# A change to a kernel

A Trainium2 kernel in raw Bass. Each change is traced through the code before it is run; then its result is given, and at the end why.

## The inputs

The reference program's inputs, by name, type and shape:

~~~text
x: float32 [8, 256, 512]
ctx_2048: float32 [8, 256, 512]
L0_xattn_gamma: float32 []
L0_ffn_gate_up_packed: int32 [2816, 64]
L0_ffn_gate_up_scales: float16 [4, 2816]
L0_ffn_down_packed: int32 [512, 176]
L0_ffn_down_scales: float16 [11, 512]
L1_xattn_Wq: float32 [512, 512]
L1_xattn_bq: float32 [512]
L1_xattn_Wkv: float32 [512, 1024]
L1_xattn_bkv: float32 [1024]
L1_xattn_Wp: float32 [512, 512]
L1_xattn_bp: float32 [512]
L1_ffn_w1: float32 [2048, 512]
L1_ffn_b1: float32 [2048]
L1_ffn_w2: float32 [512, 2048]
L1_ffn_b2: float32 [512]
~~~

## The kernel

This version passes the check below. Parts that the changes do not touch are left out, as marked.

~~~python
from contextlib import ExitStack
import concourse.bass as bass
from concourse import mybir
F32 = mybir.dt.float32
F16 = mybir.dt.float16
# ... lines 6 to 11 stand in the diff
P = 128
B, SEQ, DM = 8, 256, 512
TOK = B * SEQ
NT = TOK // P
CH = DM // P
D0 = 32
HT = P // D0
H1, D1 = 16, 32
FI = 1408
FG = FI // P
FF = 2048
FC = FF // P
TC = 512
NTC = TOK // TC
TPC = TC // P
WS = 8
WP = FF * DM // P // WS
LN_EPS = 1e-5
RMS_EPS = 1e-6
Q_EPS = 1e-8
ROUND = 1.5 * 2.0 ** 23
SIGN_AND_VALUE = 0x81C00000 - 2 ** 32
# ... lines 34 to 39 stand in the diff
class Counter:
    def __init__(self, eng, sem, base=0):
        self.eng, self.sem, self.base, self.n = eng, sem, base, 0
    def count(self, ins):
        ins.then_inc(self.sem, 1)
        self.n += 1
        return self.base + self.n
    def link(self, ins):
        self.eng.wait_ge(self.sem, self.count(ins))
def wait(eng, sem, n):
    if not isinstance(n, int) or n > 0:
        eng.wait_ge(sem, n)
def wait_before(eng, sem, n, passed):
    wait(eng, sem, n)
# ... lines 54 to 59 left out
def newton(v, own, ve, y, t):
    own.link(v.tensor_tensor(t, y, y, ALU.mult))
    own.link(v.tensor_tensor(t, t, ve, ALU.mult))
    own.link(v.tensor_scalar(t, t, -0.5, 1.5, ALU.mult, ALU.add))
    own.link(v.tensor_tensor(y, y, t, ALU.mult))
def inverse_root(v, own, ve, y, t):
    own.link(v.tensor_scalar(y.bitcast(I32), ve.bitcast(I32), 1, None, ALU.logical_shift_right))
    own.link(v.tensor_scalar(y.bitcast(I32), y.bitcast(I32), -1.0, ROOT_GUESS, ALU.mult, ALU.add))
    for _ in range(3):
        newton(v, own, ve, y, t)
def normaliser(v, own, env):
# ... lines 71 to 74 left out
    own.link(v.tensor_scalar(ve[:, :], mv[:, :, 1], LN_EPS, None, ALU.add))
    inverse_root(v, own, ve[:, :], rstd[:, :], tmp[:, :])
def build(nc, x_in, ctx_in, ctxT_in, gamma_in, gu_in, gus_in, dn_in, dns_in, wq_in, bq_in, wkv_in,
          bkv_in, wp_in, bp_in, w1_in, b1_in, w2_in, b2_in, out):
    with ExitStack() as ctx:
        def sb(name, shape, dt):
            return ctx.enter_context(nc.sbuf_tensor(name, shape, dt))
# ... lines 82 to 91 left out
        env["part"], env["shift"] = sb("part", [P, 1], I32), sb("shift", [P, 1], I32)
        constants(env, gamma_in)
        ffn = ctx.enter_context(ExitStack())
        env["raw_gu"] = ffn.enter_context(nc.sbuf_tensor("raw_gu", [P, CH, 2 * FI], I32))
        env["w_gu"] = ffn.enter_context(nc.sbuf_tensor("w_gu", [P, CH, 2 * FI], F16))
# ... lines 97 to 100 left out
        env["KT"] = sb("KT", [P, H1, TOK], BF16)
# ... lines 102 to 107 left out
            env["V"] = asb("V", [P, H1, NT, D1], BF16)
# ... lines 109 to 111 left out
            env["q_scale"] = asb("q_scale", [P, NT * H1], F32)
            queries(env, wq_in, bq_in)
            env["e_sum"] = asb("e_sum", [P, NT * H1 * 2], F32)
# ... lines 115 to 117 left out
def constants(env, gamma_in):
    nc, gamma = env["nc"], env["gamma"]
    with ExitStack() as ctx:
# ... lines 121 to 124 left out
        block = ctx.enter_context(nc.Block())
        @block.vector
        def _(v):
            v.wait_ge(numbered, 1)
            v.tensor_scalar(shift[:, :], part[:, :], 7, 2, ALU.bitwise_and,
                            ALU.logical_shift_left).then_inc(numbered, 1)
            v.wait_ge(numbered, 2)
            v.tensor_scalar(shift[:, :], shift[:, :], 28, None, ALU.bitwise_xor)
        @block.sync
        def _(sp):
            sp.dma_start(gamma[:, :], gamma_in.partition_broadcast(P)).then_inc(g_loaded, 16)
            sp.wait_ge(g_loaded, 16)
        @block.gpsimd
        def _(pool):
            pool.iota(part[:, :], pattern=[[0, 1]], base=0, channel_multiplier=1).then_inc(numbered, 1)
            pool.memset(env["ones_f"][:, :], 1.0)
            pool.memset(env["id_f"][:, :], 0.0).then_inc(blank, 1)
            pool.memset(env["id_b"][:, :], 0.0).then_inc(blank, 1)
            pool.wait_ge(blank, 2)
            for m in (env["id_f"], env["id_b"]):
                pool.affine_select(out=m[:, :], in_=m[:, :], compare_op=ALU.not_equal, fill=1.0, base=0,
                                   pattern=[[-1, P]], channel_multiplier=1)
def mix_rows(env, x_in, ctx_in, ctxT_in, gu_in):
# ... lines 148 to 150 left out
    NU = HT * LC
    with ExitStack() as ctx:
        def sb(name, shape, dt):
            return ctx.enter_context(nc.sbuf_tensor(name, shape, dt))
        def pb(name, shape, dt):
            return ctx.enter_context(nc.psum_tensor(name, shape, dt))
        def sem(name):
            return ctx.enter_context(nc.semaphore(name))
# ... lines 159 to 179 left out
        prob = sb("prob", [P, 4, DM], F32)
        weighed = [sb(f"weighed{i}", [P, DM], F32) for i in range(2)]
        e_sums = [sb(f"e_sums{i}", [P, DM], F32) for i in range(2)]
        rinv = sb("rinv", [P, DM], F32)
        psS = [pb(f"psS{i}", [P, DM], F32) for i in range(2)]
        psT = [pb(f"psT{i}", [P, DM], F32) for i in range(2)]
        psO = [pb(f"psO{i}", [P, DM], F32) for i in range(2)]
        psM = pb("psM", [3, NU, P], BF16)
# ... lines 188 to 195 left out
        scored, maxed = sem("m_scored"), sem("m_maxed")
        parts_ready, turned, mrow_ready = sem("m_parts"), sem("m_turned"), sem("m_mrow")
        tscored, exped, pv_done = sem("m_tscored"), sem("m_exped"), sem("m_pv_done")
        o_read, inverted, mixed_s, added = sem("m_o_read"), sem("m_inverted"), sem("m_mixed"), sem("m_added")
        block = ctx.enter_context(nc.Block())
# ... lines 201 to 203 left out
        def _(sp):
# ... lines 205 to 235 left out
        def _(pool):
# ... lines 237 to 249 left out
            def keys(j, b):
# ... lines 251 to 254 left out
            def finish(j, b):
                pool.wait_ge(inverted, HT * (j + 1))
                pool.tensor_tensor(weighed[b][:, :], weighed[b][:, :], rinv[:, :], ALU.mult).then_inc(mixed_s, 1)
                wait_before(pool, mixed_s, j + 1, pool_passed)
                xt = flat(x_sb[:, :, :])[:, bass.ds(j * DM, DM)]
                pool.tensor_tensor(xt, xt, weighed[b][:, :], ALU.add).then_inc(added, 1)
# ... lines 261 to 273 left out
        def _(act):
            def roots(j):
# ... lines 276 to 278 left out
                act.activation(ys[:, :], lnv[:, :], ACT.Exp, scale=-0.5).then_inc(ys_ready, 1)
            def exp(j, n):
# ... lines 281 to 283 left out
                act.activation(prob[:, n % 4, :], psT[n % 2][:, :], ACT.Exp,
                               scale=float(D0) ** -0.5).then_inc(exped, 1)
            def high_keys(j, b):
                act.wait_ge(c_in_s[b], 32 * (j - b) + 64)
                wait(act, k_sub_ready, j)
                act.activation(k_hi[:, :, :], cs[b][:, :, :], ACT.Copy).then_inc(k_own, 1)
            def mask_keys(j):
                act.wait_ge(k_own, j + 1)
                wait(act, k_ready, j)
                act.activation(k_sub[:, :, :], k_hi[:, :, :], ACT.Copy, scale=k_lo[:, :]).then_inc(k_sub_ready, 1)
            def collect(j, b, h):
# ... lines 295 to 298 left out
                act.activation(weighed[b][h * D0:(h + 1) * D0, :], psO[h % 2][h * D0:(h + 1) * D0, :],
                               ACT.Copy, scale=gamma[h * D0:(h + 1) * D0, :]).then_inc(o_read, 1)
                act.activation(e_sums[b][h * D0:(h + 1) * D0, :], psO[h % 2][other:other + D0, :],
                               ACT.Copy).then_inc(o_read, 1)
# ... lines 303 to 327 left out
        def _(v):
# ... lines 329 to 430 left out
        def _(pe):
            def score(j, b, n):
                h, c = n // LC, n % LC
                g = NU * j + n
                if n == 0:
                    pe.wait_ge(q_ready, j + 1)
                    pe.wait_ge(k_ready, j + 1)
                wait(pe, maxed, g - 1)
                pe.matmul(psS[n % 2][:, :], qs[b][:, h, c * P:(c + 1) * P], ks[b][:, h, :],
                          start=True, stop=True).then_inc(scored, 1)
# ... lines 441 to 451 left out
            def weigh(j, b, n):
                h, c = n // LC, n % LC
                if n == 0:
                    pe.wait_ge(v_in_s[b], 32 * (j - b) + 64)
                pe.wait_ge(exped, NU * j + n + 1)
                if c == 0:
                    wait(pe, o_read, 2 * (HT * j + h - 1))
                pe.matmul(psO[h % 2][:, :], vs[b][:, c, h, :], prob[:, n % 4, :],
                          start=(c == 0), stop=(c == LC - 1)).then_inc(pv_done, 1)
# ... lines 461 to 493 left out
def gated_ffn(env, gus_in, dn_in, dns_in):
    nc, x_sb, id_f, mv, rstd = (env[n] for n in ("nc", "x_sb", "id_f", "mv", "rstd"))
    with ExitStack() as ctx:
        def sb(name, shape, dt):
            return ctx.enter_context(nc.sbuf_tensor(name, shape, dt))
        def pb(name, shape, dt):
            return ctx.enter_context(nc.psum_tensor(name, shape, dt))
        def sem(name):
            return ctx.enter_context(nc.semaphore(name))
# ... lines 503 to 513 left out
        junk = sb("g_junk", [P, DM], BF16)
# ... lines 515 to 523 left out
        block = ctx.enter_context(nc.Block())
# ... lines 525 to 531 left out
        def _(sp):
            sp.dma_start(gu_half[:, :, :], gus_in).then_inc(scales_loaded, 16)
            sp.dma_start(raw_dn[:, :, :], dn_in.rearrange("(g p) n -> p g n", p=P)).then_inc(dn_loaded, 16)
            sp.dma_start(flat(dn_scale[:, :, :]), dns_in.partition_broadcast(P)).then_inc(dn_loaded, 16)
        @block.gpsimd
        def _(pool):
            def turn(t, last=False):
                for p in range(FG):
                    m = FG * t + p
                    for i in SIDES:
                        a, b = part_sum[0][i][p % 3], part_sum[1][i][p % 3]
                        pool.wait_ge(folded, 4 * m + 2 * i + 2)
                        pool.tensor_tensor(a[:, :], a[:, :], b[:, :], ALU.add).then_inc(totalled, 1)
            over_chunks(pool, turn)
        @block.vector
        def _(v):
            def normalise(t, k):
                wait(v, turned, TPC * t - TPC + 1 + k)
                at = t * TPC + k
                v.tensor_scalar(xn[k][:, :], flat(x_sb[:, :, :])[:, bass.ds(at * DM, DM)],
                                flat(mv[:, :, :])[:, bass.ds(2 * at, 1)], rstd[:, bass.ds(at, 1)],
                                ALU.subtract, ALU.mult).then_inc(xn_ready, 1)
# ... lines 554 to 558 left out
            def unpack_down():
# ... lines 560 to 565 left out
                v.scalar_tensor_tensor(out=words.bitcast(F32), in0=words.bitcast(F32), scalar=2.0 ** 126,
                                       in1=flat(dn_scale[:, :, :]), op0=ALU.mult,
                                       op1=ALU.mult).then_inc(dn_steps, 1)
            def hidden(t, p):
# ... lines 570 to 573 left out
                v.tensor_tensor(hT[:, p, :], part_sum[0][0][p % 3][:, :], part_sum[0][1][p % 3][:, :],
                                ALU.mult).then_inc(h_ready, 1)
# ... lines 576 to 580 left out
            def finish(t, k):
                xt = flat(x_sb[:, :, :])[:, bass.ds((t * TPC + k) * DM, DM)]
                v.scalar_tensor_tensor(out=xt, in0=y[k][:, :], scalar=root[:, k:k + 1], in1=xt,
                                       op0=ALU.mult, op1=ALU.add).then_inc(added, 1)
            def after(t, k):
                at = t * TPC + k
                wait_before(v, added, at + 1, dve_passed)
                v.bn_stats(flat(env["stats"][:, :, :])[:, bass.ds(at * 6, 6)],
                           flat(x_sb[:, :, :])[:, bass.ds(at * DM, DM)]).then_inc(after_s, 1)
            def turn(t, first=False, last=False):
                for p in range(FG):
                    n = 2 * (FG * t + p)
                    for i in SIDES:
                        for g in (2, 3):
# ... lines 595 to 597 left out
                            v.scalar_tensor_tensor(out=acc[:, :], in0=psG[g][:, :],
                                                   scalar=gu_scale[:, i * FG + p, g:g + 1], in1=acc[:, :],
                                                   op0=ALU.mult, op1=ALU.add).then_inc(folded, 1)
# ... lines 601 to 634 left out
        def _(act):
            def high_part(t, k):
                act.wait_ge(turned, TPC * t + k + 1)
                if k == 0:
                    wait(act, grouped, 2 * CH * FG * t)
                act.activation(xT[0][:, :, k * P:(k + 1) * P], psX[k % 2][:, :, :],
                               ACT.Copy).then_inc(hi_ready, 1)
# ... lines 642 to 645 left out
            def turn(t, last=False):
                for p in range(FG):
# ... lines 648 to 650 left out
                    for i in SIDES:
                        for g in (0, 1):
                            act.wait_ge(grouped, CH * (n + i) + g + 1)
                            act.activation(part_sum[g][i][p % 3][:, :], psG[g][:, :], ACT.Copy,
                                           scale=gu_scale[:, i * FG + p, g:g + 1]).then_inc(scaled, 1)
# ... lines 656 to 658 left out
                for k in range(TPC):
# ... lines 660 to 662 left out
                    act.activation(y[k][:, :], psY[k % 2][:, :], ACT.Copy).then_inc(squared, 1)
                    wait(act, squared, 2 * (TPC * t + k))
                    act.activation(junk[:, :], psY[k % 2][:, :], ACT.Square,
                                   accum_out=square[:, k:k + 1]).then_inc(squared, 1)
# ... lines 667 to 674 left out
        def _(pe):
            def transpose(t, k):
# ... lines 677 to 680 left out
                last.then_inc(turned, 1)
            def turn(t, first=False, last=False):
# ... lines 683 to 695 left out
                for k in range(TPC):
                    wait(pe, squared, 2 * (TPC * t + k - 1))
                    for f in range(FG):
                        mm = pe.matmul(psY[k % 2][:, :], hT[:, f, k * P:(k + 1) * P], w_dn[:, f, :],
                                       start=(f == 0), stop=(f == FG - 1))
                    mm.then_inc(y_done, 1)
# ... lines 702 to 710 left out
def keys_values(env, ctxT_in, wkv_in, bkv_in):
    nc, KT, V, v_scale, id_f, id_b = (env[n] for n in ("nc", "KT", "V", "v_scale", "id_f", "id_b"))
    with ExitStack() as ctx:
        def sb(name, shape, dt):
            return ctx.enter_context(nc.sbuf_tensor(name, shape, dt))
        def pb(name, shape, dt):
            return ctx.enter_context(nc.psum_tensor(name, shape, dt))
        def sem(name):
            return ctx.enter_context(nc.semaphore(name))
        w = sb("k_w", [P, CH, 2 * DM], F32)
        bias = sb("k_bias", [P, 2 * DM], F32)
# ... lines 722 to 726 left out
        parts = [sb(f"k_parts{i}", [P, H1, 4, D1], BF16) for i in range(2)]
        scale, inv = sb("k_scale", [P, H1], F32), sb("k_inv", [P, H1], F32)
# ... lines 729 to 734 left out
        psK = pb("k_psK", [P, DM], F32)
        psV = pb("k_psV", [P, DM], F32)
        psT = [pb(f"k_psT{i}", [P, H1, P], BF16) for i in range(2)]
        psA = pb("k_psA", [P, CH, P], F32)
# ... lines 739 to 742 left out
        sp_passed, act_passed, dve_passed = (sem(f"k_{n}_passed") for n in ("sp", "act", "dve"))
        (k_done, v_done, k_read, v_read, khat_ready, hi_ready, parts_ready, turned, kt_ready,
         own_s, abs_ready, abs_turned, diag_ready, spread, v_ready) = (sem(f"k_{n}") for n in (
             "k_done", "v_done", "k_read", "v_read", "khat_s", "hi", "parts_s", "turned", "kt",
             "own", "abs", "abs_turned", "diag_s", "spread", "v_s"))
        block = ctx.enter_context(nc.Block())
        heads = (P, H1, D1)
        @block.sync
        def _(sp):
            def fetch(t, b):
                wait_before(sp, v_done, t - 1, sp_passed)
                src = ctxT_in[:, bass.ds(t * P, P)].rearrange("(c p) n -> p c n", p=P)
                sp.dma_start(cT[b][:, :, :], src).then_inc(c_in[b], 16)
            fetch(0, 0)
            sp.dma_start(w[:, :, 0:DM], wkv_in[:, 0:DM].rearrange("(c p) n -> p c n", p=P)).then_inc(w_in, 16)
            sp.dma_start(w[:, :, DM:], wkv_in[:, DM:].rearrange("(c p) n -> p c n", p=P)).then_inc(wv_in, 16)
            sp.dma_start(bias[:, :], bkv_in.partition_broadcast(P)).then_inc(b_in, 16)
            fetch(1, 1)
            in_pairs(sp, fetch, 2, NT)
        @block.gpsimd
        def _(pool):
            for b in range(2):
                pool.memset(parts[b][:, :, 3, :], 0.0).then_inc(blank, 1)
            pool.wait_ge(row_ready, 1)
            for t in range(1, NT, 2):
                pool.tensor_tensor(vf[:, t, :], vf[:, t, :], inv_row[:, :], ALU.mult).then_inc(pool_scaled, 1)
        @block.scalar
# ... lines 770 to 776 stand in the diff
                    wait_before(act, abs_ready, t, act_passed)
                act.activation(size[b][:, :], flat(vf[:, :, :])[:, bass.ds(t * DM, DM)],
                               ACT.Abs).then_inc(v_sized, 1)
                act.wait_ge(khat_ready, t + 1)
                wait(act, turned, t - 1)
                act.activation(parts[b][:, :, 0, :], khat[:, :].rearrange("p (h d) -> p h d", d=D1),
                               ACT.Copy).then_inc(hi_ready, 1)
                if before:
                    store(t - 1, 1 - b)
            act.wait_ge(blank, 2)
            turn(0, 0, before=False)
            turn(1, 1)
            in_pairs(act, turn, 2, NT)
            store(NT - 1, 1)
        @block.vector
        def _(v):
            def turn(t, b):
                own = Counter(v, own_s, 8 * t)
                v.wait_ge(k_done, t + 1)
                v.tensor_tensor(k[:, :], psK[:, :], bias[:, 0:DM], ALU.add).then_inc(k_read, 1)
                wait_before(v, v_done, t + 1, dve_passed)
                vt = flat(vf[:, :, :])[:, bass.ds(t * DM, DM)]
                v.tensor_tensor(vt, psV[:, :], bias[:, DM:], ALU.add).then_inc(v_read, 1)
                k3, n3, h3, r3 = (m[:, :].rearrange("p (h d) -> p h d", d=D1) for m in (k, kn, khat, rest))
                v.wait_ge(k_read, t + 1)
                own.link(v.tensor_reduce(scale[:, :], k3, AX.X, ALU.max, apply_absolute_value=True))
                own.link(v.tensor_scalar(scale[:, :], scale[:, :], 1.0 / 127.0, Q_EPS, ALU.mult, ALU.max))
                own.link(v.reciprocal(inv[:, :], scale[:, :]))
                own.link(v.tensor_tensor(n3, k3, inv[:, :].unsqueeze(2).to_broadcast(heads), ALU.mult))
                own.link(v.tensor_scalar(kn[:, :], kn[:, :], ROUND, ROUND, ALU.add, ALU.subtract))
                v.tensor_tensor(h3, n3, scale[:, :].unsqueeze(2).to_broadcast(heads),
                                ALU.mult).then_inc(khat_ready, 1)
# ... lines 809 to 825 left out
            own.link(v.reduce_max(v_scale[:, :], psA[:, :, :], AX.X))
            own.link(v.tensor_scalar(v_scale[:, :], v_scale[:, :], 1.0 / 127.0, Q_EPS, ALU.mult, ALU.max))
            own.link(v.reciprocal(v_inv[:, :], v_scale[:, :]))
            for c in range(CH):
                v.tensor_scalar(diag[:, c, :], id_f[:, :], v_inv[:, c:c + 1], None,
                                ALU.mult).then_inc(diag_ready, 1)
# ... lines 832 to 834 left out
            for t in range(NT):
                if t % 2 == 0:
                    own.link(v.tensor_tensor(vf[:, t, :], vf[:, t, :], inv_row[:, :], ALU.mult))
                else:
                    v.wait_ge(pool_scaled, t // 2 + 1)
                v.tensor_scalar(V[:, :, t, :], vf[:, t, :].rearrange("p (h d) -> p h d", d=D1), ROUND,
                                ROUND, ALU.add, ALU.subtract).then_inc(v_ready, 1)
        @block.tensor
        def _(pe):
            def multiply(t, b, first=False):
                pe.wait_ge(c_in[b], 8 * (t - b) + 16)
                wait(pe, k_read, t)
                for c in range(CH):
                    mm = pe.matmul(psK[:, :], cT[b][:, c, :], w[:, c, 0:DM], start=(c == 0), stop=(c == CH - 1))
                mm.then_inc(k_done, 1)
# ... lines 850 to 852 left out
                for c in range(CH):
                    mm = pe.matmul(psV[:, :], cT[b][:, c, :], w[:, c, DM:], start=(c == 0), stop=(c == CH - 1))
                mm.then_inc(v_done, 1)
            def transpose(t, b):
                pe.wait_ge(parts_ready, t + 1)
                wait(pe, kt_ready, t - 1)
# ... lines 859 to 861 left out
                tr.then_inc(turned, 1)
# ... lines 863 to 876 left out
            for c in range(CH):
                mm = pe.matmul(psA[:, c, :], env["ones_f"][:, :], diag[:, c, :], start=True, stop=True)
            mm.then_inc(spread, 1)
def queries(env, wq_in, bq_in):
    nc, x_sb, mv, rstd, QO, q_scale, id_f, id_b = (env[n] for n in (
        "nc", "x_sb", "mv", "rstd", "QO", "q_scale", "id_f", "id_b"))
    with ExitStack() as ctx:
        def sb(name, shape, dt):
            return ctx.enter_context(nc.sbuf_tensor(name, shape, dt))
        def pb(name, shape, dt):
            return ctx.enter_context(nc.psum_tensor(name, shape, dt))
        def sem(name):
            return ctx.enter_context(nc.semaphore(name))
        w = sb("q_w", [P, CH, DM], F32)
        bias = sb("q_bias", [P, DM], F32)
# ... lines 892 to 895 left out
        scale, inv = sb("q_sc", [P, H1], F32), sb("q_inv", [P, H1], F32)
        psX = [pb(f"q_psX{i}", [P, CH, P], F32) for i in range(2)]
        psQ = [pb(f"q_psQ{i}", [P, DM], F32) for i in range(2)]
        psT = [pb(f"q_psT{i}", [P, H1, P], BF16) for i in range(2)]
        w_in, blank = sem("q_w_in"), sem("q_blank")
        act_passed, dve_passed = sem("q_act_passed"), sem("q_dve_passed")
        (xn_ready, turned, xT_ready, q_done, own_s, copied, rows_turned, stored) = (
            sem(f"q_{n}") for n in ("xn", "turned", "xT", "done", "own", "copied", "rows", "stored"))
        block = ctx.enter_context(nc.Block())
        heads = (P, H1, D1)
        @block.sync
        def _(sp):
            sp.dma_start(w[:, :, :], wq_in.rearrange("(c p) n -> p c n", p=P)).then_inc(w_in, 16)
            sp.dma_start(bias[:, :], bq_in.partition_broadcast(P)).then_inc(w_in, 16)
        @block.gpsimd
        def _(pool):
            for b in range(2):
                pool.memset(copies[b][:, :, 3, :], 0.0).then_inc(blank, 1)
        @block.vector
        def _(v):
            def normalise(t, b):
                if not isinstance(t, int) or t >= 2:
                    wait_before(v, turned, t - 1, dve_passed)
                v.tensor_scalar(xn[b][:, :], flat(x_sb[:, :, :])[:, bass.ds(t * DM, DM)],
                                flat(mv[:, :, :])[:, bass.ds(2 * t, 1)], rstd[:, bass.ds(t, 1)],
                                ALU.subtract, ALU.mult).then_inc(xn_ready, 1)
            def turn(t, b, more=True):
# ... lines 923 to 936 left out
                v.tensor_scalar(copies[b][:, :, 0:3, :], q3.unsqueeze(2).to_broadcast((P, H1, 3, D1)),
                                ROUND, ROUND, ALU.add, ALU.subtract).then_inc(copied, 1)
# ... lines 939 to 949 left out
        def _(act):
            def transposed(t, b):
                act.wait_ge(turned, t + 1)
                wait(act, q_done, t - 1)
                act.activation(xT[b][:, :, :], psX[b][:, :, :], ACT.Copy).then_inc(xT_ready, 1)
            def store(t, b):
                wait_before(act, rows_turned, t + 1, act_passed)
                act.activation(flat(QO[:, :, :])[:, bass.ds(t * H1 * P, H1 * P)], flat(psT[b][:, :, :]),
                               ACT.Copy).then_inc(stored, 1)
            def turn(t, b):
                transposed(t + 2, b)
                store(t, b)
            transposed(0, 0)
            transposed(1, 1)
            turn(0, 0)
            turn(1, 1)
            in_pairs(act, turn, 2, NT - 2)
            store(NT - 2, 0)
            store(NT - 1, 1)
        @block.tensor
        def _(pe):
            def transpose(t, b):
# ... lines 972 to 975 left out
                tr.then_inc(turned, 1)
            def multiply(t, b):
                pe.wait_ge(xT_ready, t + 1)
                wait(pe, own_s, 7 * (t - 2) + 1)
                for c in range(CH):
                    mm = pe.matmul(psQ[b][:, :], xT[b][:, c, :], w[:, c, :], start=(c == 0), stop=(c == CH - 1))
                mm.then_inc(q_done, 1)
            def rows(t, b):
                pe.wait_ge(copied, t + 1)
                wait(pe, stored, t - 1)
                for h in range(H1):
                    tr = pe.transpose(psT[b][:, h, :], copies[b][:, h, :, :].rearrange("p a b -> p (a b)"),
# ... lines 988 to 991 left out
                if more:
                    transpose(t + 2, b)
                rows(t, b)
            pe.wait_ge(w_in, 32)
            pe.wait_ge(blank, 2)
            transpose(0, 0)
            transpose(1, 1)
            multiply(0, 0)
            turn(0, 0)
            turn(1, 1)
            in_pairs(pe, turn, 2, NT - 2)
            turn(NT - 2, 0, more=False)
            rows(NT - 1, 1)
# ... lines 1005 to 1015 stand in the diff
            return ctx.enter_context(nc.sbuf_tensor(name, shape, dt))
        def pb(name, shape, dt):
# ... lines 1018 to 1051 stand in the diff
                for c in range(HK // 512):
# ... lines 1053 to 1108 stand in the diff
        def sb(name, shape, dt):
            return ctx.enter_context(nc.sbuf_tensor(name, shape, dt))
        def pb(name, shape, dt):
            return ctx.enter_context(nc.psum_tensor(name, shape, dt))
        def sem(name):
            return ctx.enter_context(nc.semaphore(name))
        w, bias = sb("p_w", [P, CH, DM], F32), sb("p_bias", [P, DM], F32)
        inv = sb("p_inv", [P, NT * H1], F32)
        o = [sb(f"p_o{i}", [P, DM], F32) for i in range(2)]
        oT = [sb(f"p_oT{i}", [P, CH, P], F32) for i in range(2)]
        psX = [pb(f"p_psX{i}", [P, CH, P], F32) for i in range(2)]
        psY = [pb(f"p_psY{i}", [P, DM], F32) for i in range(2)]
        junk = sb("p_junk", [P, WP], BF16)
        w_loaded, w_summed = sem("p_w_loaded"), sem("p_w_summed")
        w_in, own_s, biased, o_ready, turned, oT_ready, y_done, added = (
            sem(f"p_{n}") for n in ("w_in", "own", "biased", "o_ready", "turned", "oT_ready", "y_done", "added"))
        words = flat(env["KT"][:, :, :]).bitcast(F32)
        act_passed = sem("p_act_passed")
        dve_passed, after_s, norm_own = sem("p_dve_passed"), sem("p_after"), sem("p_norm_own")
        block = ctx.enter_context(nc.Block())
        Of = QO[:, :, :].rearrange("p t n -> p (t n)").bitcast(F32)
        OW = P // 2
        @block.sync
        def _(sp):
            sp.dma_start(w[:, :, :], wp_in.rearrange("(c p) n -> p c n", p=P)).then_inc(w_in, 16)
            sp.dma_start(bias[:, :], bp_in.partition_broadcast(P)).then_inc(w_in, 16)
            for raw, w_dram in zip(env["w_raw"], (w1_in, w2_in)):
                sp.dma_start(raw.rearrange("p (c n) -> p c n", n=w_dram.shape[1]),
                             w_dram.rearrange("(c p) n -> p c n", p=P)).then_inc(w_loaded, 16)
        @block.vector
        def _(v):
            def divide(t, b):
                if not isinstance(t, int) or t >= 2:
                    wait_before(v, turned, t - 1, dve_passed)
                src = Of[:, bass.ds(t * H1 * OW, DM)].rearrange("p (h d) -> p h d", d=D1)
                v.tensor_tensor(o[b][:, :].rearrange("p (h d) -> p h d", d=D1), src,
                                inv[:, bass.ds(t * H1, H1)].unsqueeze(2).to_broadcast((P, H1, D1)),
                                ALU.mult).then_inc(o_ready, 1)
            def turn(t, b, more=True):
                xt = flat(x_sb[:, :, :])[:, bass.ds(t * DM, DM)]
                v.tensor_tensor(xt, xt, bias[:, :], ALU.add).then_inc(biased, 1)
                if more:
                    divide(t + 2, b)
                v.wait_ge(biased, t + 1)
                v.wait_ge(y_done, t + 1)
                v.tensor_tensor(xt, xt, psY[b][:, :], ALU.add).then_inc(added, 1)
                wait_before(v, added, t + 1, dve_passed)
                v.bn_stats(flat(env["stats"][:, :, :])[:, bass.ds(t * 6, 6)], xt).then_inc(after_s, 1)
            own = Counter(v, own_s)
            halves = e_sum[:, :].rearrange("p (n k) -> p n k", k=2)
            own.link(v.tensor_tensor(inv[:, :], halves[:, :, 0], halves[:, :, 1], ALU.add))
            own.link(v.tensor_scalar(inv[:, :], inv[:, :], SUBNORMAL, None, ALU.mult))
# ... lines 1161 to 1172 left out
        def _(act):
            def scaled(t, b):
                act.wait_ge(turned, t + 1)
                wait(act, y_done, t - 1)
                for c in range(CH):
                    act.activation(oT[b][:, c, :], psX[b][:, c, :], ACT.Copy,
                                   scale=v_scale[:, c:c + 1]).then_inc(oT_ready, 1)
            def scaled_and_sum(t, b):
                scaled(t, b)
                for i in range(2):
                    at = 2 * (t - NT // 2) + i
                    if not isinstance(at, int) or at > 0:
                        wait_before(act, w_summed, at, act_passed)
                    act.activation(junk[:, :], words[:, bass.ds(at * WP, WP)], ACT.Abs,
                                   accum_out=env["w_sums"][:, bass.ds(at, 1)]).then_inc(w_summed, 1)
            scaled(0, 0)
            scaled(1, 1)
            in_pairs(act, scaled, 2, NT // 2)
            act.wait_ge(w_loaded, 32)
            scaled_and_sum(NT // 2, 0)
            scaled_and_sum(NT // 2 + 1, 1)
            in_pairs(act, scaled_and_sum, NT // 2 + 2, NT)
        @block.tensor
        def _(pe):
            def transpose(t, b):
                pe.wait_ge(o_ready, t + 1)
                wait(pe, oT_ready, CH * (t - 1))
                for c in range(CH):
                    tr = pe.transpose(psX[b][:, c, :], o[b][:, c * P:(c + 1) * P], id_f[:, :])
                tr.then_inc(turned, 1)
            def multiply(t, b):
                pe.wait_ge(oT_ready, CH * (t + 1))
                wait(pe, added, t - 1)
                for c in range(CH):
                    mm = pe.matmul(psY[b][:, :], oT[b][:, c, :], w[:, c, :], start=(c == 0), stop=(c == CH - 1))
                mm.then_inc(y_done, 1)
            def turn(t, b):
                multiply(t, b)
                transpose(t + 2, b)
            pe.wait_ge(w_in, 32)
            transpose(0, 0)
            transpose(1, 1)
            turn(0, 0)
            turn(1, 1)
            in_pairs(pe, turn, 2, NT - 2)
            multiply(NT - 2, 0)
            multiply(NT - 1, 1)
def ternary_ffn(env, b1_in, b2_in, out):
    nc, x_sb, id_f, mv, rstd = env["nc"], env["x_sb"], env["id_f"], env["mv"], env["rstd"]
    with ExitStack() as ctx:
        def sb(name, shape, dt):
            return ctx.enter_context(nc.sbuf_tensor(name, shape, dt))
        def pb(name, shape, dt):
            return ctx.enter_context(nc.psum_tensor(name, shape, dt))
        def sem(name):
            return ctx.enter_context(nc.semaphore(name))
        w1q = sb("t_w1q", [P, CH, FF], F16)
        w2q = sb("t_w2q", [P, FC, DM], F16)
        sums, scale, inv = (sb(f"t_{n}", [P, 2], F32) for n in ("sums", "scale", "inv"))
# ... lines 1232 to 1243 left out
        (xn_ready, turned, hi_ready, xT_ready, upped, h_ready, h_hi, h_split, y_done, biased, added) = (
            sem(f"t_{n}") for n in ("xn", "turned", "xhi", "xT", "upped", "h", "h_hi", "h_split", "y_done",
                                    "biased", "added"))
        block = ctx.enter_context(nc.Block())
# ... lines 1248 to 1253 left out
        def _(sp):
            sp.dma_start(b1[:, :], b1_in).then_inc(b_in, 16)
            sp.dma_start(b2[:, :], b2_in.partition_broadcast(P)).then_inc(b_in, 16)
            def store(j):
                wait_before(sp, added, j + 1, sp_passed)
                sp.dma_start(out[bass.ds(j * P, P), :],
                             flat(x_sb[:, :, :])[:, bass.ds(j * DM, DM)]).then_inc(out_s, 16)
            with sp.Fori(0, NT) as j:
                store(j)
            sp.wait_ge(out_s, 16 * NT)
        @block.vector
        def _(v):
            def normalise(t):
                for k in range(TPC):
                    wait(v, turned, TPC * t - TPC + 1 + k)
                    at = t * TPC + k
                    v.tensor_scalar(xn[k][:, :], flat(x_sb[:, :, :])[:, bass.ds(at * DM, DM)],
                                    flat(mv[:, :, :])[:, bass.ds(2 * at, 1)], rstd[:, bass.ds(at, 1)],
                                    ALU.subtract, ALU.mult).then_inc(xn_ready, 1)
            def scales():
                v.reduce_sum(sums[:, :], env["w_sums"][:, :].rearrange("p (w s) -> p w s", s=WS),
                             AX.X).then_inc(summed, 1)
# ... lines 1276 to 1290 left out
            def turn(t, first=False, last=False):
# ... lines 1292 to 1306 left out
                for k in range(TPC):
                    xt = flat(x_sb[:, :, :])[:, bass.ds((t * TPC + k) * DM, DM)]
                    v.tensor_tensor(xt, xt, b2[:, :], ALU.add).then_inc(biased, 1)
                for k in range(TPC):
                    xt = flat(x_sb[:, :, :])[:, bass.ds((t * TPC + k) * DM, DM)]
                    v.wait_ge(biased, TPC * t + k + 1)
                    v.wait_ge(y_done, TPC * t + k + 1)
                    v.tensor_tensor(xt, psY[k % 2][:, :], xt, ALU.add).then_inc(added, 1)
# ... lines 1315 to 1325 left out
        def _(act):
            def high_parts(t):
                for k in range(TPC):
                    act.wait_ge(turned, TPC * t + k + 1)
                    if k == 0:
                        wait(act, upped, FC * t)
                    act.activation(xT[0][:, :, k * P:(k + 1) * P], psX[k % 2][:, :, :],
                                   ACT.Copy).then_inc(hi_ready, 1)
            def turn(t, last=False):
                for p in range(FC):
                    act.wait_ge(upped, FC * t + p + 1)
                    wait(act, h_split, FC * t + p - 1)
                    act.activation(h[p % 2][:, :], psH[p % 2][:, :], ACT.Gelu,
                                   bias=b1[:, p:p + 1]).then_inc(h_ready, 1)
                if not last:
                    high_parts(t + 1)
            act.wait_ge(b_in, 32)
            high_parts(0)
            over_chunks(act, turn)
        @block.tensor
        def _(pe):
            def transpose(t):
                for k in range(TPC):
# ... lines 1349 to 1352 left out
                    tr.then_inc(turned, 1)
            def turn(t, first=False, last=False):
                pe.wait_ge(xT_ready, TPC * (t + 1))
                for p in range(FC):
                    wait(pe, h_ready, FC * t + p - 1)
                    for c in range(CH):
                        for i in range(2):
                            mm = pe.matmul(psH[p % 2][:, :], w1q[:, c, p * P:(p + 1) * P], xT[i][:, c, :],
                                           start=(c == 0 and i == 0), stop=(c == CH - 1 and i == 1))
                    mm.then_inc(upped, 1)
# ... lines 1363 to 1367 left out
                for k in range(TPC):
                    wait(pe, added, TPC * t + k - 1)
                    for f in range(FC):
                        for i in range(2):
                            mm = pe.matmul(psY[k % 2][:, :], hT[i][:, f, k * P:(k + 1) * P], w2q[:, f, :],
# ... lines 1373 to 1420 left out
~~~

## The check

Each version is built for the chip and then run in the instruction-level simulator with its race detector on. The run must end, and the outputs must be finite and agree with the reference within bounds. A version can fail by a data race, a semaphore race, a deadlock, NaN or inf, wrong values, a read of memory that it has not written, or a refusal by the build. The simulator fills memory that was never written with NaN and refuses most reads of bytes that still belong to an earlier tile.

## Change 1, to the kernel above

~~~diff
--- before.py
+++ after.py
@@ -6,6 +6,7 @@
 BF16 = mybir.dt.bfloat16
 I16 = mybir.dt.int16
 I32 = mybir.dt.int32
+U8 = mybir.dt.uint8
 ALU = mybir.AluOpType
 ACT = mybir.ActivationFunctionType
 AX = mybir.AxisListType
@@ -34,6 +35,7 @@
 ROOT_GUESS = float(0x5F3759DF)
 LN255 = 5.541263545158426
 SUBNORMAL = 2.0 ** -24
+LOW_BYTES = 0x00FF00FF
 LOG_SET = "natural_log_exp_and_others"
 def flat(ap):
     return ap.rearrange("p a b -> p (a b)")
@@ -770,7 +772,8 @@
         def _(act):
             def store(t, b):
                 wait_before(act, turned, t + 1, act_passed)
-                act.activation(KT[:, :, bass.ds(t * P, P)], psT[b][:, :, :], ACT.Copy).then_inc(kt_ready, 1)
+                act.activation(KT[:, :, bass.ds((t - b) * P + b, P, 2)], psT[b][:, :, :],
+                               ACT.Copy).then_inc(kt_ready, 1)
             def turn(t, b, before=True):
                 wait_before(act, v_read, t + 1, act_passed)
                 if not isinstance(t, int):
@@ -1005,11 +1008,11 @@
 def attend(env):
     nc, KT, V, QO, q_scale, e_sum = (env[n] for n in ("nc", "KT", "V", "QO", "q_scale", "e_sum"))
     HK = TOK // 2
-    KC = HK // P
+    KC = TOK // (2 * P)
     N = NT * H1
-    G = 2 * N
-    NS, NP, NTR = 3, 4, 6
-    LAG = 6
+    PIECES = TOK // 512
+    NM, NS, NP, NW, NV, NB = 3, 2, 3, 3, 3, 4
+    AHEAD, LAG = 2, 4
     OW = P // 2
     with ExitStack() as ctx:
         def sb(name, shape, dt):
@@ -1018,34 +1021,50 @@
             return ctx.enter_context(nc.psum_tensor(name, shape, dt))
         def sem(name):
             return ctx.enter_context(nc.semaphore(name))
-        prob = [sb(f"a_prob{i}", [P, HK], I16) for i in range(NP)]
-        probT = [sb(f"a_probT{i}", [P, KC, P], I16) for i in range(NTR)]
+        prob = [sb(f"a_prob{i}", [P, TOK], U8) for i in range(NP)]
+        pairs = [sb(f"a_pairs{i}", [P, KC, P], I16) for i in range(NW)]
+        wide = [sb(f"a_wide{i}", [P, 2, KC, P], I16) for i in range(NV)]
         less = sb("a_less", [P, N], F32)
-        junk = [sb(f"a_junk{k}", [P, HK], BF16) for k in range(2)]
-        low = [sb(f"a_low{i}", [P, 2], F32) for i in range(3)]
-        bias = [sb(f"a_bias{i}", [P, 1], F32) for i in range(3)]
+        tops = [sb(f"a_tops{i}", [P, PIECES], F32) for i in range(NB)]
+        two = [sb(f"a_two{i}", [P, 2], F32) for i in range(NB)]
+        top = [sb(f"a_top{i}", [P, 1], F32) for i in range(NB)]
+        bias = [sb(f"a_bias{i}", [P, 1], F32) for i in range(NB)]
+        psM = [pb(f"a_psM{i}", [P, 512], F32) for i in range(NM)]
         psS = [pb(f"a_psS{i}", [P, HK], F32) for i in range(NS)]
-        psO = [pb(f"a_psO{i}", [P, DM], F32) for i in range(2)]
-        scored, lowest, biased, exped = (sem(f"a_{n}") for n in ("scored", "lowest", "biased", "exped"))
-        turned = [sem(f"a_turned{i}") for i in range(NTR)]
-        weighed, o_read, negated = sem("a_weighed"), sem("a_o_read"), sem("a_negated")
+        psO = pb("a_psO", [P, DM], F32)
+        shown, topped, halved, found, biased, scored, exped = (sem(f"a_{n}") for n in (
+            "shown", "topped", "halved", "found", "biased", "scored", "exped"))
+        turned = [sem(f"a_turned{i}") for i in range(NW)]
+        evens, odds, weighed, o_read, negated = (sem(f"a_{n}") for n in ("evens", "odds", "weighed", "o_read",
+                                                                         "negated"))
         block = ctx.enter_context(nc.Block())
         KTf, QOf = flat(KT[:, :, :]), flat(QO[:, :, :])
         Of = QOf.bitcast(F32)
-        def landed(g):
-            return turned[g % NTR], 16 * (g // NTR + 1)
+        def landed(i):
+            return turned[i % NW], 32 * (i // NW + 1)
         @block.sync
         def _(sp):
-            for g in range(G):
-                sp.wait_ge(exped, g + 1)
-                if g >= NTR:
-                    sp.wait_ge(weighed, g - NTR + 1)
-                sp.dma_start_transpose(probT[g % NTR][:, :, :].bitcast(F16),
-                                       prob[g % NP][:, :].bitcast(F16)).then_inc(turned[g % NTR], 16)
+            for i in range(N):
+                for k in range(2):
+                    sp.wait_ge(exped, 2 * i + k + 1)
+                    if k == 0 and i >= NW:
+                        sp.wait_ge(evens, i - NW + 1)
+                        sp.wait_ge(odds, i - NW + 1)
+                    half = slice(k * KC // 2, (k + 1) * KC // 2)
+                    sp.dma_start_transpose(pairs[i % NW][:, half, :].bitcast(F16),
+                                           prob[i % NP][:, k * HK:(k + 1) * HK].bitcast(F16)).then_inc(
+                                               turned[i % NW], 16)
         @block.tensor
         def _(pe):
-            def score(g):
-                i, k = g // 2, g % 2
+            def show(i, c):
+                n = PIECES * i + c
+                if n >= NM:
+                    pe.wait_ge(topped, n - NM + 1)
+                keys = (i % H1) * TOK + c * 512
+                pe.matmul(psM[n % NM][:, :], QOf[:, i * P:(i + 1) * P], KTf[:, keys:keys + 512],
+                          start=True, stop=True).then_inc(shown, 1)
+            def score(i, k):
+                g = 2 * i + k
                 if g >= NS:
                     pe.wait_ge(exped, g - NS + 1)
                 keys = (i % H1) * TOK + k * HK
@@ -1053,56 +1072,99 @@
                     mm = pe.matmul(psS[g % NS][:, c * 512:(c + 1) * 512], QOf[:, i * P:(i + 1) * P],
                                    KTf[:, keys + c * 512:keys + (c + 1) * 512], start=True, stop=True)
                 mm.then_inc(scored, 1)
-            def weigh(g):
-                i, k = g // 2, g % 2
+            def weigh(i, parity):
                 t, h = i // H1, i % H1
-                if h == 0 and k == 0 and t >= 2:
-                    pe.wait_ge(o_read, t - 1)
-                pe.wait_ge(*landed(g))
+                if parity == 0:
+                    if h == 0 and t:
+                        pe.wait_ge(o_read, t)
+                    pe.wait_ge(evens, i + 1)
+                else:
+                    pe.wait_ge(odds, i + 1)
                 for c in range(KC):
-                    mm = pe.matmul(psO[t % 2][:, h * D1:(h + 1) * D1], probT[g % NTR][:, c, :].bitcast(F16),
-                                   V[:, h, k * KC + c, :], start=(k == 0 and c == 0),
-                                   stop=(k == 1 and c == KC - 1))
-                mm.then_inc(weighed, 1)
-            for g in range(G + LAG):
-                if g < G:
-                    score(g)
-                if g >= LAG:
-                    weigh(g - LAG)
+                    mm = pe.matmul(psO[:, h * D1:(h + 1) * D1], wide[i % NV][:, parity, c, :].bitcast(F16),
+                                   V[:, h, 2 * c + parity, :], start=(parity == 0 and c == 0),
+                                   stop=(parity == 1 and c == KC - 1))
+                if parity:
+                    mm.then_inc(weighed, 1)
+            for i in range(AHEAD):
+                for c in range(PIECES):
+                    show(i, c)
+            for i in range(N + LAG):
+                for k in range(2):
+                    if i + AHEAD < N:
+                        show(i + AHEAD, 2 * k)
+                        show(i + AHEAD, 2 * k + 1)
+                    if i < N:
+                        score(i, k)
+                    if i >= LAG:
+                        weigh(i - LAG, k)
         @block.vector
         def _(v):
-            def least(g):
-                i, k = g // 2, g % 2
-                v.wait_ge(scored, g + 1)
-                v.tensor_scalar(junk[k][:, :], psS[g % NS][:, :], less[:, i:i + 1], None, ALU.mult, ALU.min,
-                                accum_out=low[i % 3][:, k:k + 1]).then_inc(lowest, 1)
+            def greatest(i, c):
+                n = PIECES * i + c
+                v.wait_ge(shown, n + 1)
+                if c == 0 and i >= NB:
+                    v.wait_ge(halved, i - NB + 1)
+                v.reduce_max(tops[i % NB][:, c:c + 1], psM[n % NM][:, :], AX.X).then_inc(topped, 1)
+            def even_keys(i):
+                v.wait_ge(*landed(i))
+                if i >= NV:
+                    v.wait_ge(weighed, i - NV + 1)
+                v.tensor_scalar(wide[i % NV][:, 0, :, :].bitcast(I32), pairs[i % NW][:, :, :].bitcast(I32),
+                                LOW_BYTES, None, ALU.bitwise_and).then_inc(evens, 1)
+            def odd_keys(i):
+                v.tensor_scalar(wide[i % NV][:, 1, :, :].bitcast(I32), pairs[i % NW][:, :, :].bitcast(I32),
+                                8, LOW_BYTES, ALU.logical_shift_right, ALU.bitwise_and).then_inc(odds, 1)
+            def keep(t):
+                v.wait_ge(weighed, H1 * (t + 1))
+                v.tensor_copy(Of[:, t * H1 * OW:t * H1 * OW + DM], psO[:, :]).then_inc(o_read, 1)
+            v.tensor_scalar(less[:, :], q_scale[:, :], -1.0, None, ALU.mult).then_inc(negated, 1)
+            for i in range(AHEAD):
+                for c in range(PIECES):
+                    greatest(i, c)
+            for i in range(N + LAG):
+                for k in range(2):
+                    if i + AHEAD < N:
+                        greatest(i + AHEAD, 2 * k)
+                        if k == 0 and i >= LAG + H1 and (i - LAG) % H1 == 0:
+                            keep((i - LAG) // H1 - 1)
+                        greatest(i + AHEAD, 2 * k + 1)
+                    if 2 <= i < N + 2:
+                        if k == 0:
+                            even_keys(i - 2)
+                        else:
+                            odd_keys(i - 2)
+            keep(NT - 1)
+        @block.gpsimd
+        def _(pool):
             def offset(i):
-                v.wait_ge(lowest, 2 * i + 2)
-                v.tensor_scalar(bias[i % 3][:, :], low[i % 3][:, 0:1], low[i % 3][:, 1:2], LN255, ALU.min,
-                                ALU.add).then_inc(biased, 1)
-            def keep(t):
-                v.wait_ge(weighed, 2 * H1 * (t + 1))
-                v.tensor_copy(Of[:, t * H1 * OW:t * H1 * OW + DM], psO[t % 2][:, :]).then_inc(o_read, 1)
-            v.tensor_scalar(less[:, :], q_scale[:, :], -1.0, None, ALU.mult).then_inc(negated, 1)
-            v.wait_ge(negated, 1)
+                u = i % NB
+                pool.wait_ge(topped, PIECES * (i + 1))
+                pool.tensor_tensor(two[u][:, :], tops[u][:, 0:2], tops[u][:, 2:4], ALU.max).then_inc(halved, 1)
+                pool.wait_ge(halved, i + 1)
+                pool.tensor_tensor(top[u][:, :], two[u][:, 0:1], two[u][:, 1:2], ALU.max).then_inc(found, 1)
+                pool.wait_ge(found, i + 1)
+                if i >= NB:
+                    pool.wait_ge(exped, 2 * (i - NB + 1))
+                pool.tensor_scalar(bias[u][:, :], top[u][:, :], less[:, i:i + 1], LN255, ALU.mult,
+                                   ALU.add).then_inc(biased, 1)
+            pool.wait_ge(negated, 1)
             for i in range(N):
-                least(2 * i)
-                least(2 * i + 1)
                 offset(i)
-                if i % H1 == 6 and i > H1:
-                    keep(i // H1 - 1)
-            keep(NT - 1)
         @block.scalar
         def _(act):
             nc.scalar.preload_act_table_set(LOG_SET)
-            for g in range(G):
-                i, k = g // 2, g % 2
-                if k == 0:
-                    act.wait_ge(biased, i + 1)
-                if g >= NP:
-                    act.wait_ge(*landed(g - NP))
-                act.activation(prob[g % NP][:, :], psS[g % NS][:, :], ACT.Exp, scale=q_scale[:, i:i + 1],
-                               bias=bias[i % 3][:, :], accum_out=e_sum[:, g:g + 1]).then_inc(exped, 1)
+            for i in range(N):
+                for k in range(2):
+                    g = 2 * i + k
+                    act.wait_ge(scored, g + 1)
+                    if k == 0:
+                        act.wait_ge(biased, i + 1)
+                        if i >= NP:
+                            act.wait_ge(*landed(i - NP))
+                    act.activation(prob[i % NP][:, k * HK:(k + 1) * HK], psS[g % NS][:, :], ACT.Exp,
+                                   scale=q_scale[:, i:i + 1], bias=bias[i % NB][:, :],
+                                   accum_out=e_sum[:, g:g + 1]).then_inc(exped, 1)
 def project(env, wp_in, bp_in, w1_in, w2_in):
     nc, x_sb, QO, e_sum, v_scale, id_f = (env[n] for n in ("nc", "x_sb", "QO", "e_sum", "v_scale", "id_f"))
     with ExitStack() as ctx:
~~~

### Trace

1. The hunks in order.
 - Names: `U8`, `LOW_BYTES`.
 - `keys_values.store`: KT columns now `bass.ds((t - b) * P + b, P, 2)`.
 - `attend` constants: KC = 2048/256 = 8, PIECES = 4, NM, NS, NP, NW, NV, NB = 3, 2, 3, 3, 3, 4, AHEAD 2, LAG 4.
 - Buffers: `prob` U8, `pairs`, `wide`, `tops`, `two`, `top`, `bias`; PSUM `psM`, `psS`, a single `psO`; new semaphores.
 - sync: two half transposes per i. tensor: `show`, `score`, `weigh` by parity. vector: `greatest`, `even_keys`, `odd_keys`, `keep`. gpsimd: `offset`. scalar: exp into bytes.

2. KT layout. For t = 0, b = 0 the columns are 0, 2, ..., 254; for t = 1, b = 1 they are 1, 3, ..., 255; for t = 6 they start at 768; for t = 15 they start at 14*128 + 1 = 1793 and end at 1793 + 254 = 2047. Calls `store(t - 1, 1 - b)` and `store(NT - 1, 1)` keep b equal to the parity. Every column is written once and the last index is inside 2048. A slice end formed as start + 2*128 would be 2049; no printed line shows how the helper forms it, so only the true last element, 2047, can be judged. A stride-2 bf16 write to SBUF breaks no alignment rule.

3. Does the byte order reach the right V tile? Byte 2m holds tile 2u, token j and byte 2m+1 tile 2u+1, token j, with m = 128u + j. Half k transposes 1024 bytes = 512 words into `half` = 0:4 or 4:8, so `pairs[j, u, query]` is word 128u + j. `bitwise_and` with 0x00FF00FF keeps bytes 0 and 2, the low bytes of both words. Shift by 8 then the mask keeps bytes 1 and 3. `V[:, h, 2 * c + parity, :]` is tile 2u + parity. Correct. The Trainium skill, on DVE raw-bit mode, says logical operations and shifts are exact on the 32-bit lane and an immediate is a raw pattern, so a set top bit does no harm.

4. Values. `bias = top * less + LN255` gives -q*max + ln 255, so the greatest exponential is about 255 and a last-digit excess still rounds to 255 in a byte. `psM` and `psS` hold the same products of `QOf` and `KTf`. A word 0..255 read as F16 is a subnormal of v*2^-24, undone by `SUBNORMAL` in `project`. `e_sum[:, g:g+1]` keeps its index 2i + k. The maximum does not depend on key order.

5. PSUM: 3 banks `psM`, 2*2 banks `psS`, 1 bank `psO`: 8 of 8. Each score matmul covers 512 fp32. SBUF large buffers before: 4*2048 + 6*2048 + 2*2048 = 24576 bytes per partition. After: 3*2048 + 3*2048 + 3*4096 = 24576. Only the small columns grow.

6. Accumulation in the single `psO`: `start=(parity == 0 and c == 0)` clears the bank's bits for each head. Does it cut an open group? `weigh(i,0)`, then `weigh(i,1)`, then `weigh(i+1,0)` follow each other; between them only `psM` and `psS` are written. Head h is finished before h+1 starts. For t = 1, `wait_ge(o_read, 1)` holds the first matmul until `keep(0)` has copied. `keep(0)` waits `weighed` 16. No overlap on the bank.

7. PSUM rings. `show` n waits `topped` n-2, so the reader of n-3 is finished. `score` g waits `exped` g-1, so exp g-2 is finished. `exp` waits `scored` g+1. All closed.

8. Transposes. `DMA(i,0)` waits both `evens` and `odds` i-2, so both readers of `pairs` slot i-3 are finished. `landed(i)` waits 32*(i//3 + 1), the sum of both halves. Could an increment of a later i fill it? `DMA(i+3)` waits `evens` i+1, whose instruction follows `landed(i)`, so the count stands at a full multiple first. Both transposes issue from SP, one stream. Prob slot: `exp(i,0)` waits `landed(i-3)`, both halves. Closed.

9. `wide`: `even_keys(i)` waits `weighed` i-2, so both parities of i-3 are read. `odd_keys` follows on the same queue after that wait. `weigh` waits `evens` or `odds` i+1. Closed.

10. gpsimd chain. `tops` slot: `greatest(i+4,0)` waits `halved` i+1. `two`: guarded by `found`. `bias`: waits `exped` 2(i-3), i.e. exp(i-4,1). `top` slot u: the second instruction of `offset(i+4)` overwrites what the third of `offset(i)` reads, before the `exped` wait. Is it ordered? `topped` 4(i+5) needs `show(i+4,3)`, issued in PE iteration i+2, after `score(i+1,1)` waited `exped` 2i+2. That needs exp(i), which waited `biased` i+1. So the earlier read is complete. `less` is guarded by `negated`. No gpsimd operand is in PSUM.

11. Deadlock. Trip i = 0: eight shows and eight maxima go ahead in step, `offset(0)` needs `topped` 4, scores 0 and 1 have free slots. Middle, i = 20: PE issues `show(22,0)`, `show(22,1)`, `score(20,0)` needing `exped` 39 (exp(19,0)), then `weigh(16,0)` needing `evens` 17 and `o_read` 1. The vector engine did `even_keys(16)` at i = 18, and at 20 does `greatest(22,0)`, then `keep(0)` needing `weighed` 16, given by `weigh(15,1)` at PE i = 19. Then `even_keys(18)` needs `weighed` 16 and `landed(18)`, which needs `evens` 16 and exp(18,1). Each dependency reaches back to earlier work. Last: keep at i = 244 is `keep(14)`, since 246 < 256; the final call gives `keep(15)`. `even_keys(255)` is at i = 257, `weigh(255)` at i = 259. No cycle.

12. `keep(t)` writes over QO of tile t, heads 0 to 7. `show` and `score` of tile t come before the last `weigh` of t on PE, and matmuls complete in order. `weighed` 16(t+1) covers them.

13. Can transposed words be non-finite? `prob[...].bitcast(F16)` now packs two bytes; a high byte of 0x7C to 0x7F or 0xFC to 0xFF is an F16 inf or NaN pattern, and 255 occurs at every row's maximum, often in an odd tile. Before, words of at most 255 were subnormal. The transpose is a 2-byte move and `pairs` is read only as I32, so no arithmetic sees such a float. `wide` as F16 has words of at most 255. Only a finiteness test inside the DMA itself would object; the Trainium skill does not say, and no printed line decides it.

14. Weighing: orders, counts, banks and byte mapping all close. The riskiest new access is the overwrite of a `pairs` slot by DMA(i), closed by `sp.wait_ge(evens, i - NW + 1)` and `sp.wait_ge(odds, i - NW + 1)`. The remaining doubt is the F16 view of packed bytes, which would show as non-finite data, and after it the stepped slice end. The forecast is a pass.

Verdict before the run: it passes the check (chance of passing: 72 in 100).

### Result

The version was refused by the build.

~~~text
AssertionError: tensor_tensor on nc.gpsimd: max with in0 dt.float32, in1 dt.float32 and out dt.float32 has no Pool-engine datapath: with a floating-point out the Pool engine runs only pow, or add, subtract and mult on floating-point inputs (neuron-cc: NCC_IBIR766 "the Pool engine only supports pow/add/subtract/mult for float TensorTensor", or NCC_IXCG966 / NCC_IXCG083 when in0 is a 32- or 64-bit integer); use nc.vector.tensor_tensor
  line 117, in build: attend(env)
  line 1138, in attend: @block.gpsimd
  line 1153, in _: offset(i)
  line 1143, in offset: pool.tensor_tensor(two[u][:, :], tops[u][:, 0:2], tops[u][:, 2:4], ALU.max).then_inc(halved, 1)
~~~

## Trying a fix

The build refuses `pool.tensor_tensor(two[u][:, :], tops[u][:, 0:2], tops[u][:, 2:4], ALU.max)` in `offset`, called at line 1153: with a float32 output the Pool engine's two-tensor datapath has only pow, add, subtract and mult. The change moved `offset` from `v` to `pool` and reduced four piece maxima by pairs there. The next line, from `two` into `top`, makes the same slip; the other printed Pool `tensor_tensor` calls use `mult` or `add`. A repair must form the row maximum on an engine that has max, ordered after four `topped` increments and before `bias` is computed. `v` already owns `tops` and `reduce_max`, so one reduction there replaces both lines. Pool can keep the mult and add. The `top` slot then needs a wait on `biased` before reuse.

~~~diff
--- before.py
+++ after.py
@@ -1027,5 +1027,4 @@
         less = sb("a_less", [P, N], F32)
         tops = [sb(f"a_tops{i}", [P, PIECES], F32) for i in range(NB)]
-        two = [sb(f"a_two{i}", [P, 2], F32) for i in range(NB)]
         top = [sb(f"a_top{i}", [P, 1], F32) for i in range(NB)]
         bias = [sb(f"a_bias{i}", [P, 1], F32) for i in range(NB)]
@@ -1033,6 +1032,6 @@
         psS = [pb(f"a_psS{i}", [P, HK], F32) for i in range(NS)]
         psO = pb("a_psO", [P, DM], F32)
-        shown, topped, halved, found, biased, scored, exped = (sem(f"a_{n}") for n in (
-            "shown", "topped", "halved", "found", "biased", "scored", "exped"))
+        shown, topped, found, biased, scored, exped = (sem(f"a_{n}") for n in (
+            "shown", "topped", "found", "biased", "scored", "exped"))
         turned = [sem(f"a_turned{i}") for i in range(NW)]
         evens, odds, weighed, o_read, negated = (sem(f"a_{n}") for n in ("evens", "odds", "weighed", "o_read",
@@ -1105,6 +1104,11 @@
                 v.wait_ge(shown, n + 1)
                 if c == 0 and i >= NB:
-                    v.wait_ge(halved, i - NB + 1)
+                    v.wait_ge(found, i - NB + 1)
                 v.reduce_max(tops[i % NB][:, c:c + 1], psM[n % NM][:, :], AX.X).then_inc(topped, 1)
+            def highest(i):
+                v.wait_ge(topped, PIECES * (i + 1))
+                if i >= NB:
+                    v.wait_ge(biased, i - NB + 1)
+                v.reduce_max(top[i % NB][:, :], tops[i % NB][:, :], AX.X).then_inc(found, 1)
             def even_keys(i):
                 v.wait_ge(*landed(i))
@@ -1123,4 +1127,5 @@
                 for c in range(PIECES):
                     greatest(i, c)
+                highest(i)
             for i in range(N + LAG):
                 for k in range(2):
@@ -1135,4 +1140,6 @@
                         else:
                             odd_keys(i - 2)
+                if i + AHEAD < N:
+                    highest(i + AHEAD)
             keep(NT - 1)
         @block.gpsimd
@@ -1140,8 +1147,4 @@
             def offset(i):
                 u = i % NB
-                pool.wait_ge(topped, PIECES * (i + 1))
-                pool.tensor_tensor(two[u][:, :], tops[u][:, 0:2], tops[u][:, 2:4], ALU.max).then_inc(halved, 1)
-                pool.wait_ge(halved, i + 1)
-                pool.tensor_tensor(top[u][:, :], two[u][:, 0:1], two[u][:, 1:2], ALU.max).then_inc(found, 1)
                 pool.wait_ge(found, i + 1)
                 if i >= NB:
~~~

No float max is left on Pool. `highest(i)` waits for `topped` 4(i+1), and `greatest(i+4, 0)` waits for `found` i+1, so `tops` is ordered both ways; `biased` guards `top`. In vector trip r the new wait asks for `biased` r-1, which rests on exp(r-6, 1) and an earlier `highest`, so no cycle appears. Removing `two` frees space. The remaining risks are Pool's `tensor_scalar` form and the byte exponentials or packed transposes, which the refusal kept from running. Chance of passing: 77 in 100.

The patched version produced NaN or inf.

~~~text
NonfiniteError: a_prob0 has 25 nan elements, 0.03814697265625%
~~~

### A second try, on top of the first

The first fault is gone, since the build now passes; another that it hid shows. Twenty-five elements at 0.03814697265625% make a view of 65536 elements: 128 partitions times 512 two-byte words, which is one half of `a_prob0` as `sp.dma_start_transpose` reads it. Trace step 13 named the hazard: the changed source line views packed bytes with `.bitcast(F16)`. An odd tile's byte is the high one, and 0x7C to 0x7F or 0xFC to 0xFF there fills the exponent; with other bits set in the mantissa the word is a NaN. Earlier words stopped at 255 and stayed subnormal. These words are integer pairs that only `I32` operations read, so the transfer should move them as `I16`. Lowering the peak to 123 would also keep words finite, but would coarsen every probability.

~~~diff
--- before.py
+++ after.py
@@ -1051,6 +1051,6 @@
                         sp.wait_ge(odds, i - NW + 1)
                     half = slice(k * KC // 2, (k + 1) * KC // 2)
-                    sp.dma_start_transpose(pairs[i % NW][:, half, :].bitcast(F16),
-                                           prob[i % NP][:, k * HK:(k + 1) * HK].bitcast(F16)).then_inc(
+                    sp.dma_start_transpose(pairs[i % NW][:, half, :],
+                                           prob[i % NP][:, k * HK:(k + 1) * HK].bitcast(I16)).then_inc(
                                                turned[i % NW], 16)
         @block.tensor
~~~

Both sides of the transfer are then two-byte integers of unchanged shape, for which no bit pattern is a NaN; counts, waits and space stay as they were. The matmul still reads `wide` as F16, where the masks leave words of at most 255. The main risk is a refusal of the integer dtype: the Trainium skill's DMA page lists bf16 and fp16 for the transpose, and the passing kernel also viewed its words as F16. Later values remain untested. Chance of passing: 52 in 100.

The patched version passed the check.

The run confirms both repairs together for the check; the patched version was not run on a chip. The patch cures the refusal and gives up Pool's share of the maximum. "must form the row maximum on an engine that has max" is too strong: the message bars only Pool's `tensor_tensor` form. "then needs a wait on `biased`" is false: step 10's chain orders `top`. The second edit moves the same bytes in the same order: it only takes away the float view at which the simulated run stopped.

## Why change 1 failed

The message supplies the deciding rule: legality depends on engine, instruction form, ALU operation and the dtypes of inputs and output together. Before the change the minimum in `attend` was formed by `v.tensor_scalar`, so no Pool max was needed.

The second rule comes from the later run: the simulator checks data handed to the transpose under a float dtype as floats, even where the program means them as packed integers. One probability per `I16` word had kept the F16 view finite.

On a chip. The build refuses this version, so no program exists and nothing reaches a chip.

The trace in hindsight. Step 10 went wrong. It traced slots and semaphores through `offset` and closed legality with "No gpsimd operand is in PSUM". That checks the memory, not whether Pool has a float `ALU.max` in `tensor_tensor`; the operation was assumed legal without being checked.

The printed code gave a reason to stop there. The Pool `tensor_tensor` calls shown in the passing kernel, in `finish`, in the gated `turn` and in `keys_values`, use only `ALU.mult` and `ALU.add`, while the change brings in a max. That absence proves nothing alone, but it marks a form to check.

Step 13 raised the right question about packed bytes and left it open; the run of the first try settled it against the F16 view. Step 14 kept that doubt, yet forecast a pass and missed the new instruction form. The slot order of `top` traced in step 10 holds.

To carry over. When a change moves arithmetic to `nc.gpsimd`, check each instruction form with its ALU operation and dtype, not just its memory: a float `tensor_tensor` there takes only pow, add, subtract or mult. When a repair makes a later instruction read the buffer, move the slot's release wait to that instruction's semaphore, or show that another chain of waits orders the reuse. Move packed integers under an integer dtype where the instruction accepts one, since a float view can name NaN patterns.
